# A change to a kernel

A Trainium2 kernel in raw Bass. Each change is traced through the code before it is run; then its result is given, and at the end why.

## The inputs

From the reference program:

~~~python
kernel_name = 'mk_gnn_resnorm_d2_gnn_r8_9c9253'
~~~

The reference program's inputs, by name, type and shape:

~~~text
x: float32 [2500, 256]
src: int32 [82500]
dst: int32 [82500]
edge_attr_3: float32 [82500, 3]
edge_attr_64: float32 [82500, 64]
edge_attr_8: float32 [82500, 8]
edge_weight: float32 [82500]
L0_gnn_fc_w1: float32 [8, 64]
L0_gnn_fc_w2: float32 [64, 320]
L0_gnn_lin_w0: float32 [64, 64]
L0_gnn_lin_w1: float32 [64, 64]
L1_gnn_Wq: float32 [256, 256]
L1_gnn_bq: float32 [256]
L1_gnn_Wk: float32 [256, 256]
L1_gnn_bk: float32 [256]
L1_gnn_Wv: float32 [256, 256]
L1_gnn_bv: float32 [256]
L1_gnn_We: float32 [64, 32]
L1_gnn_be: float32 [32]
L1_gnn_Wo: float32 [256, 256]
L1_gnn_bo: float32 [256]
L1_gnn_ln1_g: float32 [256]
L1_gnn_ln1_b: float32 [256]
L1_gnn_ln2_g: float32 [256]
L1_gnn_ln2_b: float32 [256]
L1_gnn_W1: float32 [256, 1024]
L1_gnn_b1: float32 [1024]
L1_gnn_W2: float32 [1024, 256]
L1_gnn_b2: float32 [256]
L1_gnn_alpha: float32 [1]
L1_gnn_beta: float32 [1]
~~~

## The kernel

This version passes the check below. Parts that the changes do not touch are left out, as marked.

~~~python
from contextlib import ExitStack
import numpy as np
import concourse.bass as bass
from concourse import mybir
F32 = mybir.dt.float32
BF16 = mybir.dt.bfloat16
I32 = mybir.dt.int32
ALU = mybir.AluOpType
ACT = mybir.ActivationFunctionType
AX = mybir.AxisListType
P = 128
NODES = 2500
EDGES = 82500
MUL = 64
D = 4 * MUL
HEADS = 8
DH = D // HEADS
ED = 64
NB = 8
NH = 64
NPATH = 5
# ... lines 22 to 24 left out
WINDOWS = -(-NODES // P)
CHUNKS = 4
SUPER = CHUNKS * P
BLOCKS = P // HEADS
COLS = -(-(-(-EDGES // P)) // BLOCKS) * BLOCKS
GROUPS = COLS // BLOCKS
BLOCK_EDGES = GROUPS * P
SUPERS = COLS // CHUNKS
EDGES_PAD = COLS * P
NODES_PAD = WINDOWS * P
SPAN = 32
IDLE = WINDOWS
TURN = 4
TABLE = -(-(SUPERS * WINDOWS + 2 * TURN) // 512) * 512
MAX_TURNS = TABLE // TURN - 2
FAR = 4096.0
NEG = -1.0e30
# ... lines 42 to 44 left out
def step_of(nc, eng, code_row, i):
    code = eng.value_load(code_row[0:1, bass.ds(i, 1)], min_val=0, max_val=(SUPERS - 1) * SPAN + IDLE)
    sc = nc.s_assert_within(eng.snap(code // SPAN), 0, SUPERS - 1,
                            skip_runtime_bounds_check_because="a step's code holds a super-chunk's number")
    w = nc.s_assert_within(eng.snap(code % SPAN), 0, IDLE,
                           skip_runtime_bounds_check_because="a step's code holds a window's number")
    return sc, w
def one_hots(dve, g, out, sc, w):
    nodes = g.iota_node[:, bass.ds(w * P, P)].rearrange("p (a n) -> p a n", a=1).broadcast_to([P, CHUNKS, P])
    receivers = g.rec[:, bass.ds(sc * CHUNKS, CHUNKS), 0:1].broadcast_to([P, CHUNKS, P])
    return dve.tensor_tensor(out, nodes, receivers, ALU.is_equal)
def stage_tables(nc, g):
    with ExitStack() as ctx:
        def sb(name, shape, dt=F32):
            return ctx.enter_context(nc.sbuf_tensor(name, shape, dt))
# ... lines 60 to 75 left out
        after = sb("after", [P, 2])
# ... lines 77 to 91 left out
        ps_t = ctx.enter_context(nc.psum_tensor("ps_t", [P, 2, 512], F32))
        ps_n = ctx.enter_context(nc.psum_tensor("ps_n", [P, 512], F32))
        ps_c = ctx.enter_context(nc.psum_tensor("ps_c", [1, 2, 512], F32))
# ... lines 95 to 106 left out
        t_pe = ctx.enter_context(nc.semaphore("t_pe"))
# ... lines 108 to 160 left out
        def _(pe):
# ... lines 162 to 178 left out
            with pe.Fori(0, blocks) as b:
# ... lines 180 to 184 left out
                mm.then_inc(t_made, 1)
        @block.vector
        def _(dve):
            done = [0]
            def then(ins):
                done[0] += 1
                ins.then_inc(t_dve, 1)
# ... lines 192 to 207 left out
            dve.tensor_reduce(length[:], vec2[:], AX.X, ALU.add).then_inc(t_len, 1)
# ... lines 209 to 239 left out
            then(dve.tensor_scalar(g.turns[:], total_i[:], TURN.bit_length() - 1, None, ALU.arith_shift_right))
            then(dve.tensor_scalar(step_blocks[:], total_i[:], 9, None, ALU.arith_shift_right))
            then(dve.tensor_copy(blocks_f[:], step_blocks[:]))
            then(dve.tensor_scalar(blocks_f[:], blocks_f[:], 1.0, float(TABLE // 512), ALU.add, ALU.min))
# ... lines 244 to 247 left out
            dve.tensor_scalar(g.starts[:, 3:], ps_n[0:1, P:P + SUPERS - 3], float(TURN), None, ALU.add)
            blocks = dve.value_load(step_blocks[0:1, 0:1], min_val=1, max_val=TABLE // 512)
            with dve.Fori(0, blocks) as b:
                steps = iota_step[:, bass.ds(b * 512, 512)]
                for c in range(2):
                    dve.tensor_scalar(from_first[:, c, :], steps, first[:, c:c + 1], None, ALU.is_ge).then_inc(t_from, 1)
                    dve.wait_ge(t_from, b * 2 + c + 1)
                    ins = dve.scalar_tensor_tensor(member[:, c, :], steps, after[:, c:c + 1], from_first[:, c, :],
                                                   ALU.is_lt, ALU.mult)
                ins.then_inc(t_mem, 1)
                dve.wait_ge(t_made, b + 1)
                dve.tensor_tensor(code_t[:], ps_c[:, 1, :], iota_step[0:1, bass.ds(b * 512, 512)],
                                  ALU.mult).then_inc(t_code, 1)
                dve.wait_ge(t_code, b * 3 + 1)
                dve.scalar_tensor_tensor(code_t[:], ps_c[:, 0, :], float(IDLE), code_t[:], ALU.add,
                                         ALU.add).then_inc(t_code, 1)
                dve.wait_ge(t_code, b * 3 + 2)
                dve.tensor_copy(g.code[:, bass.ds(b * 512, 512)], code_t[:]).then_inc(t_code, 1)
                dve.wait_ge(t_code, b * 3 + 3)
            dve.wait_ge(t_act, 1)
            then(dve.tensor_scalar(length[:], length[:], 1e-9, None, ALU.add))
            then(dve.reciprocal(inv_len[:], length[:]))
            for j in range(3):
                dve.scalar_tensor_tensor(g.rec[:, :, 1 + j], vec[:, :, j], float(np.sqrt(3.0)), inv_len[:],
                                         ALU.mult, ALU.mult)
            dve.wait_ge(t_w, 16 * 2 * (1 + NPATH))
            dve.tensor_scalar(g.w1[:], g.w1[:], 1.0 / float(np.sqrt(NB)), None, ALU.mult)
            out = 1.0 / (np.sqrt(NH) * AVG_NEIGH * np.sqrt(MUL))
            r2, r3 = 1.0 / np.sqrt(2.0), 1.0 / np.sqrt(3.0)
            for path, scale in enumerate((r2, r3 * r2, r3, r3 * r2, r3)):
                cols = g.w2[:, :, path * MUL:(path + 1) * MUL]
                dve.tensor_scalar(cols, cols, float(out * scale), None, ALU.mult)
def stage_messages(nc, g):
    with ExitStack() as ctx:
        def sb(name, shape, dt=F32):
            return ctx.enter_context(nc.sbuf_tensor(name, shape, dt))
        emb = sb("emb", [P, 2, SUPER // 2])
        hid = sb("hid", [2 * NH, 2, SUPER // 2])
        idx = sb("idx", [P, TURN, CHUNKS], I32)
        feat = sb("feat", [P, TURN, CHUNKS, 2, 4, MUL])
# ... lines 288 to 301 stand in the diff
        m_idx = ctx.enter_context(nc.semaphore("m_idx"))
        m_ask = ctx.enter_context(nc.semaphore("m_ask"))
        m_reca = ctx.enter_context(nc.semaphore("m_reca"))
        m_vsh = ctx.enter_context(nc.semaphore("m_vsh"))
# ... lines 306 to 324 stand in the diff
            load(1, 1)
            with sp.Fori(0, turns) as t:
                for u in range(TURN):
                    load(t * TURN + u + 2, u + 2)
        @block.gpsimd
        def _(pool):
# ... lines 331 to 337 stand in the diff
                for c in range(CHUNKS):
                    pool.indirect_dma_start(
# ... lines 340 to 361 stand in the diff
            def prepare(i, u, landed):
# ... lines 363 to 373 stand in the diff
                                             scale=rec_a[:, u % 2, c, 1 + j:2 + j])
                ins.then_inc(m_vsh, 1)
            prepare(0, 0, 16 * CHUNKS)
            with act.Fori(0, turns) as t:
                for u in range(1, TURN + 1):
                    prepare(t * TURN + u, u, (t + 1 + u // TURN) * (16 * CHUNKS))
# ... lines 380 to 481 stand in the diff
            return ctx.enter_context(nc.sbuf_tensor(name, shape, dt))
        w_qkv = sb("w_qkv", [P, 2, 3 * D])
        b_row = sb("b_row", [P, 3 * D])
        gain = sb("gain", [P, 2])
        shift = sb("shift", [P, 2])
# ... lines 487 to 502 left out
        ps_a = ctx.enter_context(nc.psum_tensor("ps_a2", [P, 512], F32))
        ps_u = ctx.enter_context(nc.psum_tensor("ps_u", [P, 512], F32))
        ps_n = ctx.enter_context(nc.psum_tensor("ps_n2", [P, 512], F32))
        ps_q = ctx.enter_context(nc.psum_tensor("ps_q", [P, 512], F32))
        ps_kv = ctx.enter_context(nc.psum_tensor("ps_kv", [P, 512], F32))
# ... lines 508 to 529 left out
        def _(sp):
# ... lines 531 to 539 left out
            with sp.Fori(0, WINDOWS // 2) as t:
                for u in range(2):
# ... lines 542 to 545 left out
                    rows = bass.ds(w * P, P)
                    sp.dma_start(g.k_rows[rows, :], kv[:, u, 0:D]).then_inc(p_st[u], 16)
                    sp.dma_start(g.v_rows[rows, :], kv[:, u, D:2 * D]).then_inc(p_st[u], 16)
# ... lines 549 to 552 left out
        def _(act):
            act.sem_inc(p_kv, 1)
            act.sem_inc(p_turn, 1)
            for u in range(2):
                act.sem_inc(p_st[u], 32)
# ... lines 558 to 561 left out
            def sums_out(w):
                act.wait_ge(p_turn, w + 2)
                act.activation(agg_t[:].rearrange("p a b -> p (a b)"), ps_a[:, 0:D], ACT.Copy).then_inc(p_aggt, 1)
# ... lines 565 to 573 left out
            with act.Fori(0, WINDOWS // 2) as t:
                for u in range(2):
# ... lines 576 to 578 left out
                    for k in range(2):
                        ins = act.activation(xn_t[:, k, :], ps_n[:, k * P:(k + 1) * P], ACT.Identity,
                                             bias=shift[:, k:k + 1], scale=gain[:, k:k + 1])
                    ins.then_inc(p_xnt, 1)
# ... lines 583 to 669 left out
def stage_scores(nc, g):
    with ExitStack() as ctx:
        def sb(name, shape, dt=F32):
            return ctx.enter_context(nc.sbuf_tensor(name, shape, dt))
# ... lines 674 to 677 left out
        hot = sb("hot3", [P, 2, CHUNKS, P], BF16)
# ... lines 679 to 683 left out
        part = sb("part", [P, 2, CHUNKS, HEADS])
        ps_t = ctx.enter_context(nc.psum_tensor("ps_t3", [P, 2, 2, SUPER], BF16))
        ps_e = ctx.enter_context(nc.psum_tensor("ps_e", [P, 2, 512], F32))
        ps_x = ctx.enter_context(nc.psum_tensor("ps_x", [P, 2, CHUNKS, D], F32))
# ... lines 688 to 710 left out
        def _(sp):
# ... lines 712 to 715 left out
            with sp.Fori(0, turns) as t:
                for u in range(TURN):
# ... lines 718 to 720 left out
                    sp.dma_start(ef[0:ED, u % 2, :], g.ef_t[:, bass.ds(sc * SUPER, SUPER)]).then_inc(ef_landed[u % 2], 16)
        @block.gpsimd
        def _(pool):
            pool.memset(g.score[:], 0.0).then_inc(c_zero, 1)
            pool.sem_inc(c_sum, TURN)
            def gather(s, u):
                pool.tensor_copy(idx[:, u, :], g.src_i[:, bass.ds(s * CHUNKS, CHUNKS)]).then_inc(c_idx, 1)
                pool.wait_ge(c_idx, s + 1)
                pool.sem_inc(c_ask, 1)
# ... lines 730 to 734 left out
            def landed(u, count):
                pool.wait_ge(key_landed[u], count)
                pool.sem_inc(c_land, 1)
# ... lines 738 to 741 left out
            with pool.Fori(1, SUPERS // TURN) as t:
                for u in range(TURN):
# ... lines 744 to 746 left out
                    pool.sem_inc(c_ask, 1)
# ... lines 748 to 751 left out
        def _(act):
            turns = act.value_load(g.turns[0:1, 0:1], min_val=0, max_val=MAX_TURNS)
            act.sem_inc(c_mul, 2)
            def make_hots(i, u):
                sc, w = step_of(nc, act, g.code, i)
# ... lines 757 to 759 left out
                for c in range(CHUNKS):
                    ins = act.activation(away[:, c, :], g.iota_node[:, bass.ds(w * P, P)], ACT.Abs,
                                         bias=rec_a[:, u % 2, c:c + 1], scale=-1.0)
                ins.then_inc(c_away, 1)
                act.wait_ge(c_away, i + 1)
                act.activation(hot[:, u % 2], away[:], ACT.Relu, bias=g.ones[:, 0:1], scale=-1.0).then_inc(c_hot, 1)
# ... lines 766 to 774 left out
        def _(pe):
            pe.wait_ge(c_w, 32)
            pe.wait_ge(c_id, 2)
            turns = pe.value_load(g.turns[0:1, 0:1], min_val=0, max_val=MAX_TURNS)
            with pe.Fori(0, turns) as t:
                for u in range(TURN):
                    i = t * TURN + u
                    _sc, w = step_of(nc, pe, g.code, i)
                    pe.wait_ge(c_hot, i + 1)
                    for c in range(CHUNKS):
                        mm = pe.transpose(ps_t[:, u % 2, 0, c * P:(c + 1) * P], hot[:, u % 2, c, :], ident_b[:])
                    mm.then_inc(c_turn, 1)
                    pe.wait_ge(ef_landed[u % 2], t * (16 * TURN // 2) + 16 * (u // 2 + 1))
                    pe.wait_ge(c_mul, i + 1)
                    for c in range(CHUNKS):
                        mm = pe.matmul(ps_e[:, u % 2, c * DH:(c + 1) * DH], ef[:, u % 2, c * P:(c + 1) * P], w_e[:],
                                       start=True, stop=True, skip_group_check=True)
                    mm.then_inc(c_eps, 1)
                    pe.wait_ge(c_hott, i + 1)
                    for c in range(CHUNKS):
                        for n in range(3):
                            mm = pe.matmul(ps_x[:, u % 2, c, :], hot_t[:, u % 2, c * P:(c + 1) * P],
                                           g.q3[:, bass.ds(w, 1), n, :].rearrange("p a d -> p (a d)"),
                                           start=(n == 0), stop=(n == 2), skip_group_check=True)
                    mm.then_inc(c_qx, 1)
        @block.vector
        def _(dve):
            dve.sem_inc(c_add, 1)
            dve.sem_inc(c_red, 1)
            dve.memset(ef[ED:ED + 1], 1.0).then_inc(c_id, 1)
            dve.tensor_copy(ident_b[:], g.ident[:]).then_inc(c_id, 1)
            dve.memset(part[:], 0.0).then_inc(c_add, 1)
            dve.wait_ge(c_zero, 1)
            turns = dve.value_load(g.turns[0:1, 0:1], min_val=0, max_val=MAX_TURNS)
            def add_part(i, u, sc):
                mine = g.score[:, bass.ds(sc * CHUNKS, CHUNKS), :]
                dve.wait_ge(c_add, i + 2)
                dve.wait_ge(c_red, i + 1)
                dve.tensor_tensor(mine, mine, part[:, (u + 1) % 2], ALU.add).then_inc(c_add, 1)
            with dve.Fori(0, turns) as t:
                for u in range(TURN):
                    i = t * TURN + u
                    if u == 0:
                        sc, _w = step_of(nc, dve, g.code, i)
                    dve.wait_ge(c_land, sc + 1)
                    dve.wait_ge(c_eps, i + 3)
                    slot = nc.s_assert_within(dve.snap(sc % TURN), 0, TURN - 1,
                                              skip_runtime_bounds_check_because="a remainder of TURN")
                    rows = key[:, bass.ds(slot, 1)].rearrange("p a c h d -> p (a c) h d")
                    k = k_edge[:, u % 2]
                    edge_part = ps_e[:, u % 2, 0:CHUNKS * DH].rearrange("p (c h d) -> p c h d", c=CHUNKS, h=1)
# ... lines 826 to 832 stand in the diff
                    dve.wait_ge(c_sum, i + 1 + TURN)
                    dve.wait_ge(c_qx, i + 1)
                    flat = k.rearrange("p c h d -> p (c h d)")
                    dve.tensor_tensor(flat, flat, ps_x[:, u % 2].rearrange("p c d -> p (c d)"),
# ... lines 837 to 843 stand in the diff
        def sb(name, shape, dt=F32):
            return ctx.enter_context(nc.sbuf_tensor(name, shape, dt))
        best = sb("best", [P, WINDOWS + 1, HEADS])
        hot = sb("hot4", [P, CHUNKS, P])
        hot_t = sb("hot_t4", [P, CHUNKS, P])
# ... lines 849 to 853 left out
        ps_m = ctx.enter_context(nc.psum_tensor("ps_m", [P, HEADS, P], F32))
        ps_h = ctx.enter_context(nc.psum_tensor("ps_h4", [P, CHUNKS, P], F32))
        ps_b = ctx.enter_context(nc.psum_tensor("ps_b", [P, CHUNKS, HEADS], F32))
# ... lines 857 to 868 left out
        def _(sp):
            sp.dma_start(g.dst_r[:], bass.AP(g.dst_row.tensor, 0, [[BLOCK_EDGES, BLOCKS], [0, HEADS],
# ... lines 871 to 873 left out
        def _(pe):
            steps = pe.value_load(g.apart_steps[0:1, 0:1], min_val=1, max_val=TABLE)
            with pe.Fori(0, steps) as i:
                pe.wait_ge(a_most, i + 1)
                for h in range(HEADS):
                    mm = pe.transpose(ps_m[:, h, :], most[:, h, :], g.ident[:])
                mm.then_inc(a_turn, 1)
            with pe.Fori(0, steps) as i:
                _sc, w = step_of(nc, pe, g.code, i)
                pe.wait_ge(a_hot, i + 1)
                for c in range(CHUNKS):
                    mm = pe.transpose(ps_h[:, c, :], hot[:, c, :], g.ident[:])
                mm.then_inc(a_hott, 1)
                pe.wait_ge(a_out, i + 1)
                for c in range(CHUNKS):
                    mm = pe.matmul(ps_b[:, c, :], hot_t[:, c, :],
                                   best[:, bass.ds(w, 1), :].rearrange("p a h -> p (a h)"), start=True, stop=True,
                                   skip_group_check=True)
                mm.then_inc(a_max, 1)
        @block.vector
        def _(dve):
            LINKS = 5 + 3 * CHUNKS - 2
            dve.memset(best[:], NEG)
            dve.tensor_tensor(g.score[:], g.score[:],
                              g.ew[:].rearrange("p (c h) -> p c h", h=1).broadcast_to([P, COLS, HEADS]),
                              ALU.mult).then_inc(a_start, 1)
            dve.wait_ge(a_start, 1)
            steps = dve.value_load(g.apart_steps[0:1, 0:1], min_val=1, max_val=TABLE)
            with dve.Fori(0, steps) as i:
                link = [i * LINKS]
                def then(ins):
                    link[0] = link[0] + 1
                    ins.then_inc(a_link, 1)
                    dve.wait_ge(a_link, link[0])
                sc, w = step_of(nc, dve, g.code, i)
# ... lines 909 to 911 left out
                for c in range(CHUNKS):
                    out = most if c == 0 else mine
                    at = hot[:, c:c + 1, :].broadcast_to([P, HEADS, P])
                    score = s[:, c, :].rearrange("p (h a) -> p h a", a=1).broadcast_to([P, HEADS, P])
                    then(dve.tensor_tensor(out[:], at, score, ALU.mult))
                    ins = dve.tensor_tensor(out[:], out[:], outside[:, c:c + 1, :].broadcast_to([P, HEADS, P]),
# ... lines 918 to 924 left out
                rows = best[:, bass.ds(w, 1), :].rearrange("p a h -> p (a h)")
                then(dve.tensor_tensor(rows, rows, step_best[:], ALU.max))
            with dve.Fori(0, steps) as i:
                sc, w = step_of(nc, dve, g.code, i)
                one_hots(dve, g, hot[:], sc, w).then_inc(a_hot, 1)
# ... lines 930 to 933 left out
                dve.scalar_tensor_tensor(there, ps_b[:], g.unsorted[:], there, ALU.mult, ALU.add).then_inc(a_link2, 1)
                dve.wait_ge(a_link2, i + 1)
def stage_softmax(nc, g):
    with ExitStack() as ctx:
        def sb(name, shape, dt=F32):
            return ctx.enter_context(nc.sbuf_tensor(name, shape, dt))
        row = sb("row", [P, BLOCK_EDGES])
# ... lines 941 to 949 left out
        ps_r = ctx.enter_context(nc.psum_tensor("ps_r", [P, 4, 512], F32))
        ps_e = ctx.enter_context(nc.psum_tensor("ps_e4", [P, 512], F32))
        x_ew = ctx.enter_context(nc.semaphore("x_ew"))
        x_turn = ctx.enter_context(nc.semaphore("x_turn"))
# ... lines 954 to 960 left out
        GB = 4
# ... lines 962 to 1001 left out
        def _(dve):
# ... lines 1003 to 1043 left out
            for n in range(NG):
                part = slice(n * GB * P, min((n + 1) * GB, GROUPS) * P)
                dve.scalar_tensor_tensor(row[:, part], top[:, part], g.sorted[:], row[:, part], ALU.mult,
                                         ALU.add).then_inc(x_dve, 1)
# ... lines 1048 to 1053 left out
def stage_values(nc, g):
    with ExitStack() as ctx:
        def sb(name, shape, dt=F32):
            return ctx.enter_context(nc.sbuf_tensor(name, shape, dt))
        idx = sb("idx5", [P, TURN, CHUNKS], I32)
        val = sb("val", [P, TURN, CHUNKS, HEADS, DH])
        hot = sb("hot5", [P, 2, CHUNKS, P])
        msg = sb("msg5", [P, 2, CHUNKS, D + HEADS])
        ps_a = ctx.enter_context(nc.psum_tensor("ps_a5", [P, 2, 512], F32))
# ... lines 1063 to 1074 left out
        def _(sp):
# ... lines 1076 to 1082 left out
            for tile, b, n in ((g.b_o, g.bo, D), (g.b_2, g.b2, D), (g.alpha_s, g.alpha, 1), (g.beta_s, g.beta, 1)):
                sp.dma_start(tile[:], b.rearrange("(a d) -> a d", a=1).broadcast_to([P, n])).then_inc(v_ahead, 16)
# ... lines 1085 to 1093 left out
        def _(pool):
            pool.sem_inc(v_msg, TURN)
            def gather(u, count):
                pool.wait_ge(v_idx[u], count)
                pool.sem_inc(v_ask, 1)
# ... lines 1099 to 1103 left out
            def landed(u, count):
                pool.wait_ge(val_landed[u], count)
                pool.sem_inc(v_land, 1)
            for u in range(TURN):
                gather(u, 16)
                if u > 0:
                    landed(u - 1, 16 * CHUNKS)
            with pool.Fori(1, SUPERS // TURN) as t:
                for u in range(TURN):
                    steps = pool.value_load(g.starts[0:1, bass.ds(t * TURN + u, 1)], min_val=TURN,
                                            max_val=TABLE + TURN)
                    pool.wait_ge(v_msg, steps)
                    pool.sem_inc(v_ask, 1)
                    gather(u, (t + 1) * 16)
                    landed((u - 1) % TURN, t * (16 * CHUNKS) if u == 0 else (t + 1) * (16 * CHUNKS))
            landed(TURN - 1, 16 * CHUNKS * (SUPERS // TURN))
        @block.tensor
        def _(pe):
            turns = pe.value_load(g.turns[0:1, 0:1], min_val=0, max_val=MAX_TURNS)
            pe.wait_ge(v_clear, 1)
            with pe.Fori(0, turns) as t:
                for u in range(TURN):
# ... lines 1126 to 1128 left out
                    for c in range(CHUNKS):
                        mm = pe.matmul(ps_a[:, u % 2, 0:D + HEADS], hot[:, u % 2, c, :], msg[:, u % 2, c, :],
                                       start=(c == 0), stop=(c == CHUNKS - 1))
                    mm.then_inc(v_sum, 1)
        @block.vector
        def _(dve):
            dve.sem_inc(v_sum, 2)
            dve.sem_inc(v_acc, 1)
            dve.memset(ps_a[:], 0.0).then_inc(v_clear, 1)
            dve.wait_ge(v_clear, 1)
            turns = dve.value_load(g.turns[0:1, 0:1], min_val=0, max_val=MAX_TURNS)
            def add_sums(i, u, w):
                dve.wait_ge(v_sum, i + 2)
                dve.wait_ge(v_acc, i + 1)
                dve.tensor_tensor(g.acc[:, bass.ds(w, 1), :], g.acc[:, bass.ds(w, 1), :],
                                  ps_a[:, (u + 1) % 2:(u + 1) % 2 + 1, 0:D + HEADS], ALU.add).then_inc(v_acc, 1)
            with dve.Fori(0, turns) as t:
                for u in range(TURN):
# ... lines 1147 to 1153 stand in the diff
                    one_hots(dve, g, hot[:, u % 2], sc, w)
                    dve.wait_ge(v_p, i + 1)
                    dve.wait_ge(v_land, sc + 1)
                    slot = nc.s_assert_within(dve.snap(sc % TURN), 0, TURN - 1,
                                              skip_runtime_bounds_check_because="a remainder of TURN")
                    rows = val[:, bass.ds(slot, 1)].rearrange("p a c h d -> p (a c) h d")
                    p = m[:, :, D:].rearrange("p c (h d) -> p c h d", d=1).broadcast_to([P, CHUNKS, HEADS, DH])
                    dve.tensor_tensor(m[:, :, 0:D].rearrange("p c (h d) -> p c h d", h=HEADS), rows, p,
# ... lines 1162 to 1168 stand in the diff
    HALF = FT // 2
    with ExitStack() as ctx:
        def sb(name, shape, dt=F32):
            return ctx.enter_context(nc.sbuf_tensor(name, shape, dt))
        den = sb("den", [P, HEADS])
        att = sb("att", [P, D])
# ... lines 1175 to 1188 left out
        ps_a = ctx.enter_context(nc.psum_tensor("ps_a6", [P, 512], F32))
        ps_o = ctx.enter_context(nc.psum_tensor("ps_o", [P, 512], F32))
        ps_n = ctx.enter_context(nc.psum_tensor("ps_n6", [P, 512], F32))
        ps_f = ctx.enter_context(nc.psum_tensor("ps_f", [P, FT, P], F32))
        ps_y = ctx.enter_context(nc.psum_tensor("ps_y", [P, 512], F32))
# ... lines 1194 to 1223 left out
        def _(act):
            def attention_out(w):
                act.wait_ge(o_turn, w + 1)
                act.activation(att_t[:].rearrange("p a b -> p (a b)"), ps_a[:, 0:D], ACT.Copy).then_inc(o_attt, 1)
            def normed_out(w):
                act.wait_ge(o_turn2, w + 1)
                for k in range(2):
                    ins = act.activation(xn_t[:, k, :], ps_n[:, k * P:(k + 1) * P], ACT.Identity,
                                         bias=g.ln2_shift[:, k:k + 1], scale=g.ln2_gain[:, k:k + 1])
                ins.then_inc(o_xnt, 1)
            def gelu(w, half):
                act.wait_ge(o_ff, w * 2 + half + 1)
                for f in range(half * HALF, (half + 1) * HALF):
                    ins = act.activation(gel[:, f, :], ps_f[:, f, :], ACT.Gelu, bias=g.b1_s[:, f:f + 1])
                ins.then_inc(o_gel, 1)
# ... lines 1239 to 1253 left out
        def _(pe):
            def turn_attention(w):
                pe.wait_ge(o_att, w + 1)
                for k in range(2):
                    mm = pe.transpose(ps_a[:, k * P:(k + 1) * P], att[:, k * P:(k + 1) * P], g.ident[:])
                mm.then_inc(o_turn, 1)
            def project(w):
                pe.wait_ge(o_attt, w + 1)
                for k in range(2):
                    mm = pe.matmul(ps_o[:, 0:D], att_t[:, k, :], g.w_o[:, k, :], start=(k == 0), stop=(k == 1))
                mm.then_inc(o_o, 1)
            def turn_normed(w):
                pe.wait_ge(o_xn, w + 1)
                for k in range(2):
                    mm = pe.transpose(ps_n[:, k * P:(k + 1) * P], xn[:, k * P:(k + 1) * P], g.ident[:])
                mm.then_inc(o_turn2, 1)
            def hidden(half):
                for f in range(half * HALF, (half + 1) * HALF):
                    for k in range(2):
                        mm = pe.matmul(ps_f[:, f, :], g.w_1[:, k, f * P:(f + 1) * P], xn_t[:, k, :],
                                       start=(k == 0), stop=(k == 1), skip_group_check=True)
                mm.then_inc(o_ff, 1)
            def output(fs):
                for f in fs:
                    mm = pe.matmul(ps_y[:, 0:D], gel[:, f, :], g.w_2[:, f, :], start=(f == 0), stop=(f == FT - 1),
                                   skip_group_check=True)
# ... lines 1280 to 1297 left out
        def _(dve):
            dve.sem_inc(o_read, 1)
            for u in range(2):
                dve.sem_inc(o_st[u], 16)
# ... lines 1302 to 1310 left out
            def divide(w):
# ... lines 1312 to 1316 left out
                dve.tensor_tensor(att[:].rearrange("p (h d) -> p h d", h=HEADS),
                                  now[:, 0:D].rearrange("p (h d) -> p h d", h=HEADS),
                                  den[:].rearrange("p (h d) -> p h d", d=1).broadcast_to([P, HEADS, DH]),
                                  ALU.mult).then_inc(o_att, 1)
            def attention(w, u):
                link = [w * FIRST]
                def then(ins):
                    link[0] = link[0] + 1
                    ins.then_inc(o_first, 1)
# ... lines 1326 to 1328 left out
                then(dve.tensor_tensor(t_o[:], ps_o[:, 0:D], g.b_o[:], ALU.add))
                then(dve.scalar_tensor_tensor(x2[:, u, :], t_o[:], g.alpha_s[:], x1, ALU.mult, ALU.add))
                norm(0, w, x2[:, u, :], xn[:], then).then_inc(o_xn, 1)
                dve.tensor_tensor(x2[:, u, :], x2[:, u, :], x1, ALU.add)
# ... lines 1333 to 1335 left out
            with dve.Fori(0, WINDOWS // 2) as t:
                for u in range(2):
                    w = t * 2 + u
                    link = [w * LAST]
                    def then(ins):
                        link[0] = link[0] + 1
                        ins.then_inc(o_last, 1)
# ... lines 1343 to 1346 left out
                    dve.tensor_tensor(y[:], ps_y[:, 0:D], g.b_2[:], ALU.add).then_inc(o_read, 1)
                    dve.wait_ge(o_read, w + 2)
                    then(dve.scalar_tensor_tensor(y[:], y[:], g.beta_s[:], x2[:, u, :], ALU.mult, ALU.add))
                    dve.wait_ge(o_st[u], t * 16 + 16)
                    ins = norm(1, w, y[:], res[:, u, :], then)
                    ins.then_inc(o_res, 1)
def build(nc, g):
    g.k_rows = nc.dram_tensor("k_rows", (NODES_PAD, D), F32).ap()
    g.v_rows = nc.dram_tensor("v_rows", (NODES_PAD, D), F32).ap()
    with ExitStack() as ctx:
        def sb(name, shape, dt=F32, within=ctx):
            return within.enter_context(nc.sbuf_tensor(name, shape, dt))
# ... lines 1359 to 1367 stand in the diff
        g.sorted = sb("sorted", [P, 1])
        g.unsorted = sb("unsorted", [P, 1])
        g.src_i = sb("src_i", [P, COLS], I32)
        g.ew = sb("ew", [P, COLS])
        g.rec = sb("rec", [P, COLS, 4])
        g.acc = sb("acc", [P, WINDOWS + 2, D + HEADS])
        g.w1 = sb("w1", [P, 2 * NH])
        g.w2 = sb("w2", [2 * NH, 2, NPATH * MUL])
# ... lines 1376 to 1384 left out
        with ExitStack() as runs:
            g.dst_r = sb("dst_r", [P, BLOCK_EDGES + 2], I32, within=runs)
# ... lines 1387 to 1410 left out
def by_half(a):
    rows = by_feature(a)
    return np.ascontiguousarray(rows.reshape(len(rows), SUPERS, 2, SUPER // 2).transpose(2, 0, 1, 3)
                                .reshape(2 * len(rows), EDGES_PAD // 2))
# ... lines 1415 to 1485 left out
~~~

## The check

Each version is built for the chip and then run in the instruction-level simulator with its race detector on. The run must end, and the outputs must be finite and agree with the reference within bounds. A version can fail by a data race, a semaphore race, a deadlock, NaN or inf, wrong values, a read of memory that it has not written, or a refusal by the build. The simulator fills memory that was never written with NaN and refuses most reads of bytes that still belong to an earlier tile.

## Change 1, to the kernel above

~~~diff
--- before.py
+++ after.py
@@ -288,14 +288,13 @@
         rec_a = sb("rec_a", [P, 2, CHUNKS, 4])
         vsh = sb("vsh", [P, TURN, CHUNKS, 3, 4, MUL])
         hot = sb("hot", [P, 2, CHUNKS, P])
-        msg = sb("msg", [P, CHUNKS, 3, 4, MUL])
+        msg = sb("msg", [P, 2, CHUNKS, 3, 4, MUL])
         ps_h = ctx.enter_context(nc.psum_tensor("ps_h", [2 * NH, 2, 512], F32))
         ps_w = ctx.enter_context(nc.psum_tensor("ps_w", [P, CHUNKS, 512], F32))
         ps_a = ctx.enter_context(nc.psum_tensor("ps_a", [P, 2, 512], F32))
         m_zero = ctx.enter_context(nc.semaphore("m_zero"))
         m_emb = [ctx.enter_context(nc.semaphore(f"m_emb{u}")) for u in range(2)]
         m_snd = [ctx.enter_context(nc.semaphore(f"m_snd{u}")) for u in range(TURN)]
-        m_emb_used = ctx.enter_context(nc.semaphore("m_emb_used"))
         m_hps = ctx.enter_context(nc.semaphore("m_hps"))
         m_hid = ctx.enter_context(nc.semaphore("m_hid"))
         m_w = ctx.enter_context(nc.semaphore("m_w"))
@@ -306,19 +305,18 @@
         m_cross = ctx.enter_context(nc.semaphore("m_cross"))
         m_dot = ctx.enter_context(nc.semaphore("m_dot"))
         m_prod = ctx.enter_context(nc.semaphore("m_prod"))
-        m_msg = ctx.enter_context(nc.semaphore("m_msg"))
         m_used = ctx.enter_context(nc.semaphore("m_used"))
         m_clear = ctx.enter_context(nc.semaphore("m_clear"))
         m_acc = ctx.enter_context(nc.semaphore("m_acc"))
         block = ctx.enter_context(nc.Block())
         @block.sync
         def _(sp):
-            sp.sem_inc(m_emb_used, 2)
+            sp.sem_inc(m_hps, 2)
             turns = sp.value_load(g.turns[0:1, 0:1], min_val=0, max_val=MAX_TURNS)
             sp.wait_ge(m_zero, 1)
             def load(i, u):
                 sc, _w = step_of(nc, sp, g.code, i)
-                sp.wait_ge(m_emb_used, i + 1)
+                sp.wait_ge(m_hps, i + 1)
                 sp.dma_start(emb[0:2 * NB, u % 2, :],
                              g.emb_t[:, bass.ds(sc * (SUPER // 2), SUPER // 2)]).then_inc(m_emb[u % 2], 16)
             load(0, 0)
@@ -331,7 +329,7 @@
             turns = pool.value_load(g.turns[0:1, 0:1], min_val=0, max_val=MAX_TURNS)
             def gather(i, u):
                 sc, _w = step_of(nc, pool, g.code, i)
-                pool.wait_ge(m_prod, i * 2 + 2)
+                pool.wait_ge(m_prod, i + 1)
                 pool.tensor_copy(idx[:, u, :], g.src_i[:, bass.ds(sc * CHUNKS, CHUNKS)]).then_inc(m_idx, 1)
                 pool.wait_ge(m_idx, i + 1)
                 pool.sem_inc(m_ask, 1)
@@ -340,22 +338,11 @@
                         out=feat[:, u, c, 0, :, :].rearrange("p a b -> p (a b)"), out_offset=None, in_=g.x_rows,
                         in_offset=bass.IndirectOffsetOnAxis(ap=idx[:, u, c:c + 1], axis=0),
                     ).then_inc(m_snd[u], 16)
-            def cross(i, u):
-                pool.wait_ge(m_vsh, i + 1)
-                pool.sem_inc(m_ask, 1)
-                v = vsh[:, u % TURN]
-                for k in range(3):
-                    a, b = (k + 1) % 3, (k + 2) % 3
-                    ins = pool.tensor_tensor(feat[:, u % TURN, :, 1, 1 + k, :], v[:, :, b, 1 + a, :], v[:, :, a, 1 + b, :],
-                                             ALU.subtract)
-                ins.then_inc(m_cross, 1)
             for u in range(TURN - 1):
                 gather(u, u)
-            cross(0, 0)
             with pool.Fori(0, turns) as t:
                 for u in range(TURN):
                     gather(t * TURN + u + TURN - 1, (u + TURN - 1) % TURN)
-                    cross(t * TURN + u + 1, u + 1)
         @block.scalar
         def _(act):
             turns = act.value_load(g.turns[0:1, 0:1], min_val=0, max_val=MAX_TURNS)
@@ -363,11 +350,11 @@
                 sc, _w = step_of(nc, act, g.code, i)
                 act.activation(rec_a[:, u % 2, :, :], g.rec[:, bass.ds(sc * CHUNKS, CHUNKS), :],
                                ACT.Copy).then_inc(m_reca, 1)
-                act.wait_ge(m_hps, i + 1)
+                act.wait_ge(m_hps, i + 3)
                 act.activation(hid[:, u % 2, :], ps_h[:, u % 2, 0:SUPER // 2], ACT.Silu).then_inc(m_hid, 1)
                 act.wait_ge(m_reca, i + 1)
                 act.wait_ge(m_snd[u % TURN], landed)
-                act.wait_ge(m_prod, i * 2 + 2)
+                act.wait_ge(m_prod, i + 1)
                 for c in range(CHUNKS):
                     for j in range(3):
                         ins = act.activation(vsh[:, u % TURN, c, j, :, :], feat[:, u % TURN, c, 0, :, :], ACT.Copy,
@@ -380,102 +367,92 @@
         @block.tensor
         def _(pe):
             turns = pe.value_load(g.turns[0:1, 0:1], min_val=0, max_val=MAX_TURNS)
-            def hidden(i, u, landed):
+            def hidden(u, landed):
                 pe.wait_ge(m_emb[u % 2], landed)
                 pe.matmul(ps_h[:, u % 2, 0:SUPER // 2], g.w1[:], emb[:, u % 2, :], start=True, stop=True,
                           skip_group_check=True).then_inc(m_hps, 1)
-                pe.wait_ge(m_hps, i + 1)
-                pe.sem_inc(m_emb_used, 1)
-            def weights(i, u, c):
-                half, at = c // 2, (c % 2) * P
-                pe.matmul(ps_w[:, c, 0:NPATH * MUL], hid[:, u % 2, at:at + P], g.w2[:, half, :], start=True,
-                          stop=True).then_inc(m_w, 1)
-            hidden(0, 0, 16)
-            hidden(1, 1, 16)
-            pe.wait_ge(m_hid, 1)
-            for c in range(CHUNKS):
-                weights(0, 0, c)
+            def weights(i, u):
+                pe.wait_ge(m_hid, i + 1)
+                for c in (0, 2, 1, 3):
+                    half, at = c // 2, (c % 2) * P
+                    rows = slice(half * NH, (half + 1) * NH)
+                    mm = pe.matmul(ps_w[:, c, 0:NPATH * MUL], hid[rows, u % 2, at:at + P], g.w2[rows, half, :],
+                                   start=True, stop=True, skip_group_check=True)
+                    mm.then_inc(m_w, 1)
+            hidden(0, 16)
+            hidden(1, 16)
+            weights(0, 0)
             pe.wait_ge(m_clear, 1)
             with pe.Fori(0, turns) as t:
                 for u in range(TURN):
                     i = t * TURN + u
-                    hidden(i + 2, u, t * (16 * TURN // 2) + 16 * (u // 2 + 2))
-                    pe.wait_ge(m_acc, i + 1)
+                    hidden(u, t * (16 * TURN // 2) + 16 * (u // 2 + 2))
+                    pe.wait_ge(m_prod, i + 1 + TURN)
+                    weights(i + 1, u + 1)
+                    out = ps_a[:, u % 2, :]
                     for c in range(CHUNKS):
-                        if c % 2 == 0:
-                            pe.wait_ge(m_msg, i * 2 + c // 2 + 1)
-                        out = ps_a[:, u % 2, :]
-                        rows = msg[:, c].rearrange("p a b c -> p a (b c)")
+                        rows = msg[:, u % 2, c].rearrange("p a b c -> p a (b c)")
                         pe.matmul(out[:, 0:D], hot[:, u % 2, c, :], rows[:, 0, :], start=(c == 0), stop=False,
                                   skip_group_check=True)
-                        pe.matmul(out[:, MUL:D], hot[:, u % 2, c, :], rows[:, 2, MUL:D], start=False,
-                                  stop=(c == CHUNKS - 1), skip_group_check=True).then_inc(m_used, 1)
-                        if c == 0:
-                            pe.wait_ge(m_hid, i + 2)
-                        weights(i + 1, u + 1, c)
+                        pe.matmul(out[:, 0:D], hot[:, u % 2, c, :], rows[:, 1, :], start=False, stop=False,
+                                  skip_group_check=True)
+                        mm = pe.matmul(out[:, MUL:D], hot[:, u % 2, c, :], rows[:, 2, MUL:D], start=False,
+                                       stop=(c == CHUNKS - 1), skip_group_check=True)
+                    mm.then_inc(m_used, 1)
         @block.vector
         def _(dve):
-            dve.sem_inc(m_prod, 2 * TURN)
-            dve.sem_inc(m_used, CHUNKS)
-            dve.sem_inc(m_acc, 1)
+            dve.sem_inc(m_prod, TURN)
+            dve.sem_inc(m_used, 2)
             dve.memset(emb[:], 0.0).then_inc(m_zero, 1)
             dve.memset(ps_a[:], 0.0).then_inc(m_clear, 1)
             dve.wait_ge(m_clear, 1)
             turns = dve.value_load(g.turns[0:1, 0:1], min_val=0, max_val=MAX_TURNS)
             def add_sums(i, u, w):
-                dve.wait_ge(m_used, i * CHUNKS + CHUNKS)
-                dve.wait_ge(m_acc, i + 1)
                 dve.tensor_tensor(g.acc[:, bass.ds(w, 1), 0:D], g.acc[:, bass.ds(w, 1), 0:D],
-                                  ps_a[:, (u + 1) % 2:(u + 1) % 2 + 1, 0:D], ALU.add).then_inc(m_acc, 1)
-            def sum_paths(i, pair):
-                m = msg[:, pair * 2:pair * 2 + 2]
-                dve.wait_ge(m_prod, i * 2 + pair + 1 + 2 * TURN)
-                dve.tensor_tensor(m[:, :, 0], m[:, :, 0], m[:, :, 1], ALU.add).then_inc(m_msg, 1)
-            sc, w = step_of(nc, dve, g.code, 0)
-            one_hots(dve, g, hot[:, 0], sc, w)
+                                  ps_a[:, u % 2:u % 2 + 1, 0:D], ALU.add).then_inc(m_acc, 1)
             with dve.Fori(0, turns) as t:
                 for u in range(TURN):
                     i = t * TURN + u
-                    dve.wait_ge(m_vsh, i + 1)
-                    v, f = vsh[:, u], feat[:, u]
-                    dot = f[:, :, 1, 0, :]
-                    dve.tensor_tensor(dot, v[:, :, 0, 1, :], v[:, :, 1, 2, :], ALU.add).then_inc(m_dot, 1)
-                    if u == 0:
+                    sc, w = step_of(nc, dve, g.code, i)
+                    if u < 2:
                         _sc, w_before = step_of(nc, dve, g.code_before, i)
                     else:
-                        w_before = w_now
+                        w_before = earlier.pop(0)
+                    if u == 0:
+                        earlier = []
+                    earlier.append(w)
+                    v, f = vsh[:, u], feat[:, u]
+                    at = lambda row, part: v.offset + row * D + part * MUL
+                    cut = lambda offset, step: bass.AP(v.tensor, offset, [v.ap[0], [3 * D, CHUNKS], [step, 2], [1, MUL]])
+                    dot = f[:, :, 1, 0, :]
+                    dve.wait_ge(m_used, i + 1)
+                    one_hots(dve, g, hot[:, u % 2], sc, w)
+                    add_sums(i, u, w_before)
+                    dve.wait_ge(m_vsh, i + 1)
+                    dve.tensor_tensor(dot, v[:, :, 0, 1, :], v[:, :, 1, 2, :], ALU.add).then_inc(m_dot, 1)
+                    dve.tensor_tensor(f[:, :, 1, 1, :], v[:, :, 2, 2, :], v[:, :, 1, 3, :], ALU.subtract)
+                    dve.tensor_tensor(f[:, :, 1, 2:4, :], cut(at(0, 3), D - 2 * MUL), cut(at(2, 1), MUL - 2 * D),
+                                      ALU.subtract).then_inc(m_cross, 1)
                     dve.wait_ge(m_dot, i * 2 + 1)
                     dve.tensor_tensor(dot, dot, v[:, :, 2, 3, :], ALU.add).then_inc(m_dot, 1)
-                    for pair in range(2):
-                        two = slice(pair * 2, pair * 2 + 2)
-                        dve.wait_ge(m_used, i * CHUNKS + pair * 2 + 2)
-                        dve.wait_ge(m_w, i * CHUNKS + pair * 2 + 2)
-                        wt = ps_w[:, two, 0:NPATH * MUL].rearrange("p c (a b) -> p c a b", a=NPATH)
-                        dve.tensor_tensor(msg[:, two, 2, 1:4, :], wt[:, :, 4:5, :].broadcast_to([P, 2, 3, MUL]),
-                                          v[:, two, :, 0, :], ALU.mult)
-                        if pair == 0:
-                            dve.wait_ge(m_dot, i * 2 + 2)
-                        dve.tensor_tensor(msg[:, two, 0:2, 0, :], wt[:, :, 0:2, :], f[:, two, :, 0, :], ALU.mult)
-                        if pair == 0:
-                            dve.wait_ge(m_cross, i + 1)
-                        for c in range(2):
-                            by = wt[:, c, 2:4, :].rearrange("p (a o) b -> p a o b", o=1)
-                            ins = dve.tensor_tensor(msg[:, pair * 2 + c, 0:2, 1:4, :],
-                                                    by.broadcast_to([P, 2, 3, MUL]), f[:, pair * 2 + c, :, 1:4, :],
-                                                    ALU.mult)
-                        ins.then_inc(m_prod, 1)
-                        if pair == 0:
-                            add_sums(i, u, w_before)
-                            if u == 0:
-                                _sc, w_now = step_of(nc, dve, g.code, i)
-                            else:
-                                w_now = w
-                        else:
-                            sc, w = step_of(nc, dve, g.code, i + 1)
-                        sum_paths(i, pair)
-                    one_hots(dve, g, hot[:, (u + 1) % 2], sc, w)
-            _sc, w_before = step_of(nc, dve, g.code_before, turns * TURN)
-            add_sums(turns * TURN, TURN, w_before)
+                    m = msg[:, u % 2]
+                    wt = ps_w[:, :, 0:NPATH * MUL].rearrange("p c (a b) -> p c a b", a=NPATH)
+                    dve.wait_ge(m_w, i * CHUNKS + CHUNKS)
+                    dve.tensor_tensor(m[:, :, 2, 1:4, :], wt[:, :, 4:5, :].broadcast_to([P, CHUNKS, 3, MUL]),
+                                      v[:, :, :, 0, :], ALU.mult)
+                    dve.tensor_tensor(m[:, :, 0, 1:4, :], wt[:, :, 2:3, :].broadcast_to([P, CHUNKS, 3, MUL]),
+                                      f[:, :, 0, 1:4, :], ALU.mult)
+                    dve.wait_ge(m_cross, i + 1)
+                    dve.tensor_tensor(m[:, :, 1, 1:4, :], wt[:, :, 3:4, :].broadcast_to([P, CHUNKS, 3, MUL]),
+                                      f[:, :, 1, 1:4, :], ALU.mult)
+                    dve.wait_ge(m_dot, i * 2 + 2)
+                    dve.tensor_tensor(m[:, :, 0:2, 0, :], wt[:, :, 0:2, :], f[:, :, :, 0, :],
+                                      ALU.mult).then_inc(m_prod, 1)
+            for k in range(2):
+                i = turns * TURN + k
+                _sc, w_before = step_of(nc, dve, g.code_before, i)
+                dve.wait_ge(m_used, i + 1)
+                add_sums(i, k, w_before)
 def stage_project(nc, g):
     with ExitStack() as ctx:
         def sb(name, shape, dt=F32):
@@ -826,7 +803,7 @@
                     dve.tensor_tensor(k, rows, edge_part.broadcast_to([P, CHUNKS, HEADS, DH]),
                                       ALU.add).then_inc(c_sum, 1)
                     if u == 0:
-                        sc_before, _w = step_of(nc, dve, g.code_before, i)
+                        sc_before, _w = step_of(nc, dve, g.code_last, i)
                     next_sc, _w = step_of(nc, dve, g.code, i + 1)
                     add_part(i, u, sc_before)
                     sc_before, sc = sc, next_sc
@@ -837,7 +814,7 @@
                                       ALU.mult).then_inc(c_mul, 1)
                     dve.wait_ge(c_mul, i + 3)
                     dve.tensor_reduce(part[:, u % 2], k, AX.X, ALU.add).then_inc(c_red, 1)
-            sc_before, _w = step_of(nc, dve, g.code_before, turns * TURN)
+            sc_before, _w = step_of(nc, dve, g.code_last, turns * TURN)
             add_part(turns * TURN, TURN, sc_before)
 def stage_apart(nc, g):
     with ExitStack() as ctx:
@@ -1147,7 +1124,7 @@
                     i = t * TURN + u
                     sc, w = step_of(nc, dve, g.code, i)
                     if u == 0:
-                        _sc, w_before = step_of(nc, dve, g.code_before, i)
+                        _sc, w_before = step_of(nc, dve, g.code_last, i)
                     m = msg[:, u % 2]
                     dve.wait_ge(v_sum, i + 1)
                     dve.tensor_copy(m[:, :, D:], g.score[:, bass.ds(sc * CHUNKS, CHUNKS), :]).then_inc(v_p, 1)
@@ -1162,7 +1139,7 @@
                                       ALU.mult).then_inc(v_msg, 1)
                     add_sums(i, u, w_before)
                     w_before = w
-            _sc, w_before = step_of(nc, dve, g.code_before, turns * TURN)
+            _sc, w_before = step_of(nc, dve, g.code_last, turns * TURN)
             add_sums(turns * TURN, TURN, w_before)
 def stage_output(nc, g):
     FT = FF // P
@@ -1359,9 +1336,9 @@
         g.ident = sb("ident", [P, P])
         g.ones = sb("ones", [P, P])
         g.iota_node = sb("iota_node", [P, (WINDOWS + 1) * P])
-        codes = sb("codes", [1, TABLE + 1], I32)
+        codes = sb("codes", [1, TABLE + 2], I32)
         g.codes = codes
-        g.code, g.code_before = codes[:, 1:TABLE + 1], codes[:, 0:TABLE]
+        g.code, g.code_last, g.code_before = codes[:, 2:TABLE + 2], codes[:, 1:TABLE + 1], codes[:, 0:TABLE]
         g.turns = sb("turns", [1, 1], I32)
         g.starts = sb("starts", [1, SUPERS], I32)
         g.apart_steps = sb("apart_steps", [1, 1], I32)
~~~

### Trace

1. Hunks in order.
- `msg` becomes `[P, 2, CHUNKS, 3, 4, MUL]`. `m_emb_used` and `m_msg` go.
- SP seeds `m_hps` with 2, and loads wait `m_hps >= i + 1`.
- Pool's `gather` waits `m_prod >= i + 1`, and `cross` leaves Pool.
- ACT waits `m_hps >= i + 3` and `m_prod >= i + 1`.
- PE: `weights` contracts 64 rows; matmuls of message rows 0, 1 and 2 add into `ps_a`; `m_used` rises once a step.
- DVE: cross products through a built AP, whole-step products, and `add_sums` of step i-2 without waits.
- The score and value stages read `code_last`. `codes` grows to `TABLE + 2`.

2. Space: `msg` grows by 4·3·256·4 = 12,288 bytes per partition. The total cannot be formed from the printed lines, because the size of a live tensor is left out.

3. `m_hps`: SP adds 2 before its loads, so load 0 needs 1, load 1 needs 2, and load 2 needs 3, which is hidden 0 complete. Could PE increments stand in for SP's 2? `hidden` first waits on `m_emb`, fed by loads issued after the `sem_inc`, so no. ACT at i=0 waits 3 and at i=5 waits 8 = 2+6 matmuls. The counts agree.

4. `ps_h` and `hid` reuse: hidden(i+2) follows weights(i), which waited `m_hid >= i + 1`, so ACT has read that `ps_h` bank. ACT rewrites the `hid` slot at step i+2 after `m_hps >= i + 5`, hence after hidden(i+2). The Trainium skill's tensor engine page states that matmuls complete in program order, so weights(i) is finished. The embedding count at t=0, u=0 is 32, the second load into slot 0. This closes too.

5. `m_prod` starts at 4. Gather 4 and ACT step 4 wait 5, which is DVE step 0 done. PE at i=0 also waits 5, and at i=7 waits 12 = 4+8. That wait precedes both weights(i+1) over `ps_w` and the reads of `msg` and `hot`. `m_w` rises inside the chunk loop, four a step, and DVE waits `i * CHUNKS + CHUNKS`.

6. Half-height weights: chunks 0 and 1 use rows 0:64, chunks 2 and 3 use rows 64:128. Both operands start at the same partition, 0 or 64. Order 0, 2, 1, 3 alternates row tiles, but each chunk has its own 2 KiB bank of `ps_w`. The other half of `g.w2` had to be zero for the old full-height product to be right, and `by_half` puts half 0 first. The loads of `w2` are left out. The values should hold.

7. Cross product: D=256, MUL=64. Component 0 is v[2,2]-v[1,3]. The first built operand starts at (0,3) and steps 128, reaching 256+64 = (1,1). The second starts at (2,1) = 576 and steps -448 to 128 = (0,2). The old formula gives v[0,3]-v[2,1] and v[1,1]-v[0,2], the same. All operands have three free dimensions inside the partition row. `m_cross` is awaited before the product that reads them, and `m_dot` is awaited at both links.

8. Message sum: row 0 and row 1 are written fully, by the `1:4` products and the final `0:2, 0` product. Row 2 part 0 is never written, and PE reads only `MUL:D` of it. One `start` opens each `ps_a` bank, and the rest accumulate. Old `sum_paths` becomes an extra matmul with the same sum.

9. `m_used` starts at 2. DVE step 0 waits 1, step 2 waits 3 (PE step 0 done), and step 7 waits 8 (PE step 5 done). That frees `hot[:, u % 2]` and `msg[:, u % 2]` and completes the `ps_a` bank. PE rewrites the bank only after `m_prod >= i + 5`, behind this step's addition on DVE's FIFO. In the first two trips `ps_a` holds the memset zeros.

10. Window names: `code_before[i]` is code[i-2]. `earlier` gives u=2 the window of u=0, and u=3 that of u=1. `code_last[i]` is code[i-1], as the other stages had. Cells `codes[0]` and `codes[1]` need an IDLE value before trip 0; the writer is in left-out lines. No conclusion follows.

11. Removed waits of `add_sums`: `m_used` is restated by the caller, while `dve.wait_ge(m_acc, i + 1)` is gone. Each addition reads and writes `g.acc[:, w]`, and consecutive steps often share w. Does anything order them in the loop? After the addition, the dot instruction increments `m_dot`, and DVE waits `m_dot >= i * 2 + 1`. ScalarE and VectorE queues are strict FIFO, so the dot's completion covers the addition ahead of it. The next trip is safe, and so is the epilogue's k=0 after the final trip.

12. Epilogue, with 4 turns as an example. k=0: i=16, wait `m_used >= 17`, PE step 14 done, add bank 0. k=1: i=17, wait `m_used >= 18`, PE step 15 done, add bank 1. Between the two additions on DVE stand `step_of`, which loads a register from `codes`, and the `m_used` wait. Does either show that the k=0 addition has completed? PE step 15 waited only on `m_prod` and `m_hid`, increments that precede the epilogue, so `m_used` may already be 18. The `.then_inc(m_acc, 1)` has no waiter left anywhere in the stage.

13. Do the two additions touch the same bytes? Their windows are those of the last two steps. With about 8 super-chunks per window, two final real steps usually share a window, and two padding steps share IDLE. They differ when a window border or exactly one padding step lands there; the step count is in left-out lines. With equal w, the second addition reads what the first has just written, with no completion wait. The Trainium skill's Vector page says that the DRAIN does not make a same-engine read-after-write safe and that a semaphore removes the stale read.

14. Weighing: counts, slots, cross products and PE banks close. The fault met first is the unsynchronised pair of `g.acc` additions after the loop, dependent on the last two windows coinciding, which is likely. The unseen initial cells and the negative step are lesser doubts. The forecast is a data race on `g.acc` in the epilogue of `stage_messages`.

Verdict before the run: it fails with a data race (chance of passing: 32 in 100).

### Result

The version failed with a data race.

~~~text
RaceCondition: Single-core race (core 0)
READ(acc) without proper synchronization with prior op WRITE(acc) which is DVE instruction #1866, but this READ is only synchronized with DVE instructions through #1865.
Prior Instruction I-1436 : DVE TensorTensor out=[dt.float32@acc_set:R[DVE_tmp_1443][[5808, 128], [1, 256]]] in=[dt.float32@acc_set:R[DVE_tmp_1443][[5808, 128], [1, 256]], dt.float32@ps_a_set:[[1024, 128], [1, 256]]] op=AluOpType.add  update:S[m_acc]++1
Current Instruction I-1461 : DVE TensorTensor out=[dt.float32@acc_set:R[DVE_tmp_1468][[5808, 128], [1, 256]]] in=[dt.float32@acc_set:R[DVE_tmp_1468][[5808, 128], [1, 256]], dt.float32@ps_a_set+512:[[1024, 128], [1, 256]]] op=AluOpType.add  update:S[m_acc]++1
~~~

## Trying a fix

Steps 12 to 14 found this fault: #1866 (I-1436, `ps_a` bank 0) fits the `k = 0` addition, and I-1461 (`+512`, bank 1) the `k = 1` one. Waiting on the unawaited `m_acc` in the epilogue supplies the missing order; step 11 already orders the loop.

~~~diff
--- before.py
+++ after.py
@@ -453,4 +453,5 @@
                 _sc, w_before = step_of(nc, dve, g.code_before, i)
                 dve.wait_ge(m_used, i + 1)
+                dve.wait_ge(m_acc, i)
                 add_sums(i, k, w_before)
 def stage_project(nc, g):
~~~

Without a seed, `m_acc` has counted exactly `turns * TURN + k` additions when epilogue addition `k` is reached, so waiting for `i` covers every earlier addition and cannot hang. Only DVE increments it, in queue order. The patch takes no memory. What remains is a fault the race hid: wrong values from the half-height weights or the window cells, or a race in a later stage. The order of the stages makes these lesser risks. Chance of passing: 86 in 100.

The patched version passed the check.

The run confirms that ordering the additions after the loop by `m_acc` lets the simulator pass; it was not run on a chip. The patch cures the fault: `k = 1` now waits for `k = 0`. The wait at `k = 0` is redundant, since step 11's wait covers the loop's additions. `add_sums` could have held the wait instead. The forecast's "order of the stages makes these lesser risks" lacks support: the failing run reported nothing about the values or the later stages.

## Why change 1 failed

The Vector page's rule decides: the DRAIN after an operation does not make a same-engine read after write safe. A semaphore wait gives the order; in the page's measurements one Vector operation in between also removed the stale reads, and here none is printed. Before the change, `dve.wait_ge(m_acc, i + 1)` inside `add_sums`, with a seed of 1, gave that order to every copy of the update, the one after the loop included.

Whether a chip would read stale sums here is unclear: no other Vector datapath instruction is printed between the additions, but the delay is not measured.

The trace in hindsight. Step 12 decided it, with steps 11 and 13. Step 12 has one false phrase: "PE step 15 waited only on `m_prod` and `m_hid`". `hidden` also waits on `m_emb[u % 2]`, here `m_emb[1]`; that load does not depend on the epilogue either, so the finding stands. Step 9 says that `ps_a` holds the memset zeros "in the first two trips"; that holds for the first two steps only, since a trip of the loop is four steps and step 2 already adds the sums of PE step 0. The finding is not affected. The report indicates, on the doubt of step 13, that the two windows coincided in this run, though it prints registers and not addresses. The step count and the border case there rested on left-out lines. Step 10's starting cells and step 6's zero half of `g.w2` also rested on left-out lines. Step 10 asks too much of those cells: any written code within range would do in place of IDLE, because the first additions that use them add memset zeros. The patched version keeps the negative-step operand, the half-height weights and the `codes` layout, and it passed the simulator.

To carry over. When a semaphore wait on a read-modify-write accumulator is removed because other waits in the loop cover it, check the copies of that update outside the loop, where those covering waits may be absent. Of the waiting engine's own compute instructions, a wait on another engine covers only those whose completion that engine had waited for, directly or through others, and those ahead of them in the FIFO queue.
